# A change to a kernel

A Trainium2 kernel in raw Bass. Each change is traced through the code before it is run; then its result is given, and at the end why.

## The inputs

From the reference program:

~~~python
kernel_name = 'mk_xattn_seq_d1_seqx_r4_1eb0af'
~~~

The reference program's inputs, by name, type and shape:

~~~text
x: float32 [16, 128, 320]
ctx_768: float32 [16, 128, 192]
L0_xattn_Wq: float32 [320, 320]
L0_xattn_Wk: float32 [192, 320]
L0_xattn_Wv: float32 [192, 320]
L0_xattn_Wq_ca: float32 [4, 320]
L0_xattn_Wk_ca: float32 [192, 320]
L0_xattn_Wv_ca: float32 [192, 320]
L0_xattn_Wout: float32 [320, 320]
L0_xattn_b_out: float32 [320]
~~~

## The kernel

This version passes the check below. Parts that the changes do not touch are left out, as marked.

~~~python
from contextlib import ExitStack
import concourse.bass as bass
from concourse import mybir
F32 = mybir.dt.float32
F32R = mybir.dt.float32r
BF16 = mybir.dt.bfloat16
U32 = mybir.dt.uint32
ACT = mybir.ActivationFunctionType
ALU = mybir.AluOpType
AX = mybir.AxisListType
B, S, HID = 16, 128, 320
CAD, T = 192, 4
# ... lines 13 to 16 left out
PAIRS = B // 2
KC = 3 * D
NC = 3
PAD = KC * NC
HT = HEADS * T
TD = T - 1
HD = HEADS * TD
XW = 32
XP = 128
XC = 3
CP = 2
QW = NC * 128
# ... lines 29 to 34 left out
CA_PART = [0, 1, 2, 0, 1, 0]
MAX_COL = T * len(M_PART)
# ... lines 37 to 57 left out
class Ring:
    def __init__(self, prologue, first, mid, last, epilogue):
        self.lists = dict(prologue=prologue, first=first, mid=mid, last=last, epilogue=epilogue)
    def no(self, at, name):
        n = {k: len(v) for k, v in self.lists.items()}
        if at == "prologue":
            k = self.lists["prologue"].index(name)
            return k, k % 2
        if at == "epilogue":
            k = n["prologue"] + n["first"] + (PAIRS - 2) * n["mid"] + n["last"]
            k += self.lists["epilogue"].index(name)
            return k, k % 2
        k = self.lists[at.kind].index(name)
        if at.kind == "first":
            k += n["prologue"]
            return k, k % 2
        k += n["prologue"] + n["first"] - n["mid"]
        return at.lin(n["mid"], k), (n["mid"] * at.b + k) % 2
    def ago(self, at, name):
        if at.kind == "first":
            return self.no("prologue", name)
        mid, back = self.lists["mid"], len(self.lists["mid"]) - self.lists["mid"].index(name)
        assert mid[-back:] == self.lists["first"][-back:]
        start = len(self.lists["prologue"]) + len(self.lists["first"]) - len(mid)
        return at.lin(len(mid), start - back), (len(mid) * at.b + start - back) % 2
def of_a(end, front):
    return end * ["P3T"] + front * ["QM", "MT", "XG", "QT01", "V0", "V1"]
def of_d(end, front):
    out1 = end * ["out1"]
# ... lines 87 to 96 stand in the diff
              Wout, Wout_heads, masks_in, out):
    with ExitStack() as stack:
        def sb(name, shape, dt=F32):
            return stack.enter_context(nc.sbuf_tensor(name, shape, dt))
        def ps(name, dt=F32):
# ... lines 102 to 104 left out
        wq = sb("wq", [XP, XC, QW])
# ... lines 106 to 108 left out
        wv_ca = sb("wv_ca", [CAD // 2, 2, PAD])
        wout = sb("wout", [XP, XC, HID])
        wout_heads = sb("wout_heads", [KC, NC, HID])
# ... lines 112 to 117 left out
        zeros = sb("zeros", [128, XC * 2 * S])
# ... lines 119 to 121 left out
        caT = sb("caT", [CAD // 2, 2, B * T])
        caQ = sb("caQ", [S, B * T])
        ca_rest = sb("ca_rest", [S, B * T])
        ca_parts = sb("ca_parts", [S, 2, B * T], BF16)
        ca_stack = sb("ca_stack", [S, B, 4, 32], BF16)
        ca_rows = sb("ca_rows", [128, B, S], BF16)
# ... lines 128 to 130 left out
        ca_diff = sb("ca_diff", [CAD // 2, 2, B * TD])
        k2_blocks = sb("k2_blocks", [KC, NC, B, 3 * TD])
        v2_blocks = sb("v2_blocks", [KC, NC, B, HT])
        g_blocks = sb("g_blocks", [KC, NC, B, 3, HD])
        vw_parts = [sb(f"vw_part{i}", [128, B // 4, HID], F32R) for i in range(2)]
        vw_stack = sb("vw_stack", [128, B, HID], F32R)
# ... lines 137 to 163 left out
        scores3 = sb("scores3", [S, 2, HT])
# ... lines 165 to 175 left out
        bank_d = [ps("bank_d0"), ps("bank_d1")]
        cleared = sem("cleared")
        loaded_own = sem("loaded_own")
        loaded_wq = sem("loaded_wq")
        loaded_wqT = sem("loaded_wqT")
        loaded_ca = sem("loaded_ca")
        loaded_caT = sem("loaded_caT")
        loaded_wca = sem("loaded_wca")
        loaded_wv_ca = sem("loaded_wv_ca")
        loaded_wout = sem("loaded_wout")
        loaded_wh = sem("loaded_wh")
# ... lines 187 to 195 left out
        ca_split = sem("ca_split")
        w_parts = sem("w_parts")
# ... lines 198 to 207 left out
        bias_made = sem("bias_made")
# ... lines 209 to 211 left out
        d_filled = sem("d_filled")
# ... lines 213 to 224 left out
        inverted = sem("inverted")
# ... lines 226 to 234 left out
        def g_out(masked, src, r):
            wide = 3 * TD
            for j in range(3 if r < 2 else 2):
                masked(g_blocks[:, r, :, j, 0:2 * wide].rearrange("p b (c n) -> p c b n", c=2),
                       src[0:KC, 0:2 * B * wide].rearrange("p (c b n) -> p c b n", c=2, b=B),
                       hmask[:, 0, j, 0:1])
                last = masked(g_blocks[:, r, :, j, 2 * wide:HD],
                              src[0:KC, 2 * B * wide:2 * B * wide + B * 2 * TD]
                                  .rearrange("p (b n) -> p b n", b=B), hmask[:, 0, j, 0:1])
# ... lines 244 to 254 left out
        def _(sp):
            def load_x(row, par):
                sp.dma_start(x_sb[:, par], x[bass.ds(row, 2)].rearrange("b s h -> s b h")) \
                    .then_inc(loaded_x[par], 16)
            def load_xT(pair):
                sp.dma_start(xT[:].rearrange("p c n -> p (c n)"),
                             x_cols[bass.ds(pair, 1)].rearrange("o p n -> (o p) n")) \
                    .then_inc(loaded_xT, 16)
            def load_ctx(pair):
                sp.dma_start(ctxT[:].rearrange("p c n -> p (c n)"),
                             ctx_cols[bass.ds(pair, 1)].rearrange("o p n -> (o p) n")) \
                    .then_inc(loaded_ctx, 16)
            def load_xh(pair):
                sp.dma_start(x_h[:].rearrange("p c n -> p (c n)"),
                             x_heads[bass.ds(pair, 1)].rearrange("o p n -> (o p) n")) \
                    .then_inc(loaded_xh, 16)
# ... lines 271 to 283 stand in the diff
            load_xT(1)
            sp.wait_ge(ctx_split, CTX_SPLIT)
            load_ctx(1)
            sp.dma_start(wout[:], Wout).then_inc(loaded_wout, 16)
            sp.wait_ge(a_filled, RING_A.no(FIRST, "XGa")[0] + 1)
# ... lines 289 to 291 left out
            sp.wait_ge(d_drained, RING_D.no(FIRST, "VW3")[0] + 1)
            for slot, part in enumerate(VW_PART):
                for r in range(4):
                    sp.dma_start(
                        vw_stack[HT * slot:HT * slot + HT].bitcast(F32)
                            .rearrange("p (n s) h -> p n s h", s=4)[:, :, r, :],
                        vw_parts[part][HT * r:HT * r + HT].bitcast(F32)).then_inc(vw_stacked, 16)
            def fixed(value):
                return value if isinstance(value, int) else sp.snap(value)
            def body(at):
                more, ahead = at.kind != "last", at.a != 0 or at.b + 2 < PAIRS
                first = at.kind == "first"
                if not first:
                    before = [fixed(at.lin(2, b - 2)) for b in range(2)]
                    out_made = [fixed(RING_D.no(at, f"out{b}")[0] + 1) for b in range(2)]
                    if more:
                        row = fixed(at.lin(2, 2))
                if more and ahead:
# ... lines 310 to 312 left out
                    xg_made = fixed(RING_A.no(at, "XG")[0] + 1)
                if not first:
                    for b in range(2):
                        sp.wait_ge(d_drained, out_made[b])
# ... lines 317 to 319 left out
                if more and ahead:
                    sp.wait_ge(x_split, x_done)
                    load_xT(pair)
                    sp.wait_ge(ctx_split, ctx_done)
                    load_ctx(pair)
                    sp.wait_ge(a_filled, xg_made)
                    load_xh(pair)
            body(At(0, 0, 0, "first"))
            with sp.Fori(0, (PAIRS - 2) // 2 - 1) as j:
# ... lines 329 to 333 left out
            for b in range(2):
                sp.wait_ge(d_drained, RING_D.no("epilogue", f"out{b}")[0] + 1)
                store(b, B - 2 + b)
            for b in range(2):
                sp.wait_ge(out_free[b], 16 * (PAIRS + 1))
        @block.gpsimd
        def _(pool):
            gp = nc.gpsimd
            gp.memset(ident[:], 0.0).then_inc(made, 1)
            pool.wait_ge(made, 1)
            gp.affine_select(out=ident[:], in_=ident[:], compare_op=ALU.not_equal, fill=1.0, base=0,
                             pattern=[[-1, 128]], channel_multiplier=1).then_inc(made, 1)
            pool.wait_ge(made, 2)
            gp.tensor_copy(ident16[:], ident[:]).then_inc(made, 1)
            gp.memset(m_stack[:, :, :, MAX_COL:], 0.0).then_inc(made, 1)
            pool.wait_ge(made, 4)
            gp.memset(m_stack[:, :, 0:4, MAX_COL:MAX_COL + 3], 1.0).then_inc(made, 1)
            gp.memset(m_stack[:, :, 4:8, MAX_COL + 3:MAX_COL + 6], 1.0).then_inc(made, 1)
            gp.memset(zeros[:], 0.0).then_inc(zeroed, 1)
            gp.memset(xg[:, :, :, HD:HD + 1], 1.0)
            gp.memset(xg[:, :, :, HD + 1:], 0.0).then_inc(made, 1)
            pool.wait_ge(loaded_caT, 16)
            by_token = caT[:].rearrange("c r (b t) -> c r b t", t=T)
            for r in range(2):
                gp.tensor_tensor(ca_diff[:, r].rearrange("c (b t) -> c b t", t=TD),
                                 by_token[:, r, :, 1:T],
                                 by_token[:, r, :, 0:1].broadcast_to([CAD // 2, B, TD]),
# ... lines 361 to 389 stand in the diff
                gp.tensor_tensor(rest[:, :], src, parts[:, 0, :], ALU.subtract).then_inc(done, 1)
                pool.wait_ge(done, base + 2)
                gp.tensor_tensor(parts[:, 1, :], rest[:, :], zeros[:, 0:2 * HT], ALU.add) \
                    .then_inc(done, 1)
                pool.wait_ge(done, base + 3)
            def low(at, src, parts, per, done):
                pool.wait_ge(done, at.lin(per, per + 1))
                for c in range(per - 1):
                    gp.tensor_tensor(parts[1][:, c, :], src[:, c, :], parts[0][:, c, :],
                                     ALU.subtract).then_inc(done, 1)
            def stack_m(at):
                base = at.lin(9, 9)
                pool.wait_ge(a_drained, RING_A.no(at, "MT")[0] + 1)
                split(m[:, :], m_rest, m_parts, base, m_step)
                for slot, part in sorted(enumerate(M_PART), key=lambda sp: -sp[1]):
                    dst = m_stack[:, :, :, T * slot:T * slot + T].rearrange("k b h t -> k (b h) t")
                    src = (m_rest[:, :] if part == 2 else m_parts[:, part, :]) \
                        .rearrange("k (bh t) -> k bh t", t=T)
                    if part == 2:
                        less = m_parts[:, 1, :].rearrange("k (bh t) -> k bh t", t=T)
                        gp.tensor_tensor(dst, src, less, ALU.subtract).then_inc(m_step, 1)
                    else:
                        gp.tensor_copy(dst, src).then_inc(m_step, 1)
            def low_weight(w, parts, full, n):
                pool.wait_ge(w_high, n)
                gp.tensor_tensor(parts[:, full + 1:], w[:, 0:full], parts[:, 0:full], ALU.subtract) \
                    .then_inc(w_parts, 1)
                pool.wait_ge(w_parts, 2 * n - 1)
                gp.tensor_tensor(parts[64:XP, full], w[64:XP, full], parts[64:XP, full],
                                 ALU.subtract).then_inc(w_parts, 1)
                pool.wait_ge(w_parts, 2 * n)
# ... lines 421 to 424 left out
            def twice(b):
                gp.tensor_tensor(hs[:, b, HID:], hs[:, b, HID - 64:HID], zeros[:, 0:64], ALU.add) \
                    .then_inc(hs_twice, 1)
            def body(at):
                if at.kind != "last":
                    low(at, xT, xT_r, X_SPLIT, x_split)
                if at.kind != "first":
                    pool.wait_ge(d_drained, RING_D.ago(at, "PV3")[0] + 1)
# ... lines 433 to 438 left out
                pool.wait_ge(d_drained, RING_D.no(at, "PV2")[0] + 1)
                twice(0)
                if at.kind == "last":
                    pool.wait_ge(d_drained, RING_D.no(at, "PV3")[0] + 1)
# ... lines 443 to 445 left out
        def _(act):
            def copy(dst, src, scale=1.0):
                return nc.scalar.activation(dst, src, ACT.Copy, scale=scale)
            def piece(at, name):
# ... lines 450 to 463 stand in the diff
                        ins = nc.scalar.activation(
                            k2_blocks[:, :, :, TD * j:TD * j + TD],
                            src[0:KC, 0:NC * B * TD].rearrange("p (c b t) -> p c b t", c=NC, b=B),
                            ACT.Copy, scale=hmask[:, 0, j, 0:1])
                else:
                    ins = g_out(copy, src, int(name[1]))
                ins.then_inc(a_drained, 1)
            def front(at, name):
                par = 0 if at == "prologue" else 1 - at.par
                src = piece(at, name)
                if name == "MT":
                    ins = copy(m[:, :].rearrange("k (b n) -> k b n", b=4),
                               src[:, 0:2 * S].rearrange("k (b n) -> k b n", b=4)
                                   [:, :, M_AT:M_AT + M_N])
                elif name in ("XG", "XGa"):
                    ins = copy(xg[:, :, :, 0:HD], src[:, 0:2 * HEADS * HD]
                               .rearrange("k (b h n) -> k b h n", b=2, h=HEADS))
                elif name == "QT01":
                    ins = copy(qT[:, par, 0:2, :], src[:, :].rearrange("p (c n) -> p c n", c=2),
                               SCALE)
                elif name == "QM":
                    ins = copy(qT[:, par, 2, :], src[:, 0:2 * S], SCALE)
                ins.then_inc(a_drained, 1)
            def values(src, par, b):
                copy(v_sb[0:KEYS, par, b, :], src[0:KEYS, 0:HID]).then_inc(a_drained, 1)
            def values_before(at, b):
                n, bank = RING_A.ago(at, f"V{b}")
                act.wait_ge(a_filled, n + 1)
                values(bank_a[bank], at.par, b)
            def high_x(at):
                act.wait_ge(a_filled, RING_A.ago(at, "QT01")[0] + 1)
                act.wait_ge(loaded_xT, at.lin(16, 32))
                copy(xT_r[0][:], xT[:]).then_inc(x_split, 1)
            def high_ctx(at):
                values_made = RING_A.no(at, "V1a") if at.kind == "first" else RING_A.ago(at, "V1")
                act.wait_ge(a_filled, values_made[0] + 1)
                act.wait_ge(loaded_ctx, at.lin(16, 32))
                copy(ctxT_r[0][:], ctxT[:]).then_inc(ctx_split, 1)
            def high_hidden(at, b):
                if b == 0:
                    n, bank = RING_D.no(at, "hsT0")
# ... lines 505 to 509 left out
                copy(hsT_r[0][:, b], src[:, 0:XC * S].rearrange("p (c n) -> p c n", c=XC)) \
# ... lines 511 to 522 left out
                        last = nc.scalar.activation(
                            probs[:, h, 0:keys], scores[half][:, k * keys:(k + 1) * keys], ACT.Exp,
                            bias=neg_max[:, h:h + 1], accum_out=sums[:, par, h:h + 1])
                    last.then_inc(exped, 1)
            def ca_rows_out(n):
# ... lines 528 to 537 stand in the diff
            front("prologue", "QM")
            front("prologue", "MT")
            act.wait_ge(loaded_ctx, 16)
# ... lines 541 to 560 stand in the diff
            def exps3(at):
                act.wait_ge(less3_made, at.lin(1, 1))
                nc.scalar.activation(exp3[:], less3[:], ACT.Exp, scale=SCALE).then_inc(exp3_made, 1)
            def copy_probs3(at):
                src = piece(at, "P3T")
                copy(probs3T[:, :, :], src[:, 0:2 * S].rearrange("p (b n) -> p b n", b=2)) \
                    .then_inc(a_drained, 1)
            def copy_tiles(at, k):
                n, bank = RING_D.no(at, f"PV{k}")
                act.wait_ge(tiles_weighed, at.lin(2, k + 1))
                copy(by_tile[:, k, :], bank_d[bank][:, 0:2 * S]).then_inc(tiles_out, 1)
            def copy_turned(n):
                for half in range(2):
                    act.wait_ge(turned_full, n * 2 + (half + 1))
                    copy(probsT[0:KEYS, 4 * half:4 * half + 4, :],
# ... lines 576 to 591 left out
            def body(at):
# ... lines 593 to 600 left out
                if more:
                    copy_tiles(at, 1)
                    front(at, "QM")
                copy_turned(unit(at, 2))
                if more:
                    front(at, "MT")
# ... lines 607 to 609 left out
                if more:
                    front(at, "QT01")
# ... lines 612 to 615 left out
            for b in range(2):
                act.wait_ge(last_turned, b + 1)
                copy(hsT_r[0][:, b], scores[b][:, 0:XC * S].rearrange("p (c n) -> p c n", c=XC)) \
                    .then_inc(hs_high, 1)
        @block.vector
        def _(dve):
            v = nc.vector
            def copy(dst, src):
                return v.tensor_copy(dst, src)
            def piece(at, name):
                n, bank = RING_D.no(at, name)
                dve.wait_ge(d_filled, n + 1)
# ... lines 628 to 638 stand in the diff
                    .then_inc(wq_split, 1)
                v.tensor_tensor(wq_r[64:XP, XC - 1], wq[64:XP, XC - 1], wq_r[64:XP, XC - 1],
                                ALU.subtract).then_inc(wq_split, 1)
            def low_x():
                dve.wait_ge(x_split, 1)
                v.tensor_tensor(xT_r[1][:], xT[:], xT_r[0][:], ALU.subtract).then_inc(x_split, XC)
            def pick_ca(row):
                for j in range(4):
                    rows = slice(32 * j, 32 * j + 32)
                    copy(ca_now[rows, :, j, :], ca_rows[rows, bass.ds(row, 2), :])
            def extra_values():
                src = piece("prologue", "v2T")
                dve.wait_ge(loaded_own, 16)
                for c in range(NC):
                    rows = KC if c < NC - 1 else BIAS_ROW
                    ins = v.tensor_tensor(
                        v2_blocks[0:rows, c].rearrange("p b (h t) -> p b h t", h=HEADS),
                        src[0:rows, c * B * T:(c + 1) * B * T].rearrange("p (b t) -> p b t", b=B)
                            .unsqueeze(2).broadcast_to([rows, B, HEADS, T]),
# ... lines 658 to 664 stand in the diff
                                ALU.subtract).then_inc(d_drained, 1)
            def front(at, name):
                par = 0 if at == "prologue" else 1 - at.par
                src = piece(at, name)
                if name in ("KT01", "KT01a"):
                    copy(k_rows[:].rearrange("p c b k -> p (c b k)"), src[:, 0:4 * KEYS])
                    ins = v.tensor_scalar(k_rest[:].rearrange("p c b k -> p (c b k)"),
                                          src[:, 0:4 * KEYS], rest_mask, None, ALU.mult)
                elif name == "KT2":
                    ins = copy(k_last[:, par].rearrange("p b k -> p (b k)"), src[:, 0:2 * KEYS])
                else:
                    ins = copy(m_rows[:, :, :, :],
                               src[:, 0:2 * S].bitcast(BF16)
                                   .rearrange("p (b g n) -> p b g n", b=2, g=2))
                ins.then_inc(d_drained, 1)
# ... lines 680 to 685 left out
            def split_max(at, b):
                done, base = at.lin(8, 4 * b), at.lin(2, b)
                part = ca_stack[:, bass.ds(base, 1), :, MAX_COL:MAX_COL + 6] \
# ... lines 689 to 692 left out
                copy(part[:, :, :, :, 0], whole).then_inc(max_split, 1)
                dve.wait_ge(max_split, done + 1)
                v.tensor_tensor(rest, whole, part[:, :, :, :, 0], ALU.subtract) \
                    .then_inc(max_split, 1)
                dve.wait_ge(max_split, done + 2)
                copy(part[:, :, :, :, 1], rest).then_inc(max_split, 1)
                dve.wait_ge(max_split, done + 3)
                v.tensor_tensor(part[:, :, :, :, 2], rest, part[:, :, :, :, 1], ALU.subtract) \
                    .then_inc(max_split, 1)
            def place(at, b):
                dve.wait_ge(stack_turned, at.lin(2, b + 1))
                src = scores[0].bitcast(BF16)
                for j in range(4):
                    rows = slice(32 * j, 32 * j + 32)
                    last = copy(ca_less[rows, j, :], src[rows, 0:S])
                last.then_inc(placed, 1)
            def norm(at, k):
                n = unit(at, k)
                if k < 2:
                    src = piece(at, f"PV{k}")[:, 2 * S:4 * S] \
# ... lines 713 to 715 left out
                    v.tensor_tensor(by_head[:, k], src[:, :, 0:HD],
                                    recip[:, k, :].unsqueeze(2).broadcast_to([S, HEADS, HD]),
# ... lines 718 to 721 left out
                src = piece(at, f"PV{k}")
                dve.wait_ge(inverted, n + 1)
                v.tensor_tensor(hs[:, k - 2, 0:HID].rearrange("q (h d) -> q h d", h=HEADS),
                                src[:, 0:HID].rearrange("q (h d) -> q h d", h=HEADS),
                                recip[:, k % 2, :].unsqueeze(2).broadcast_to([S, HEADS, D]),
                                ALU.mult).then_inc(d_drained, 1)
            def over_heads(at, k):
                dve.wait_ge(d_drained, RING_D.no(at, f"PV{k}")[0] + 1)
                v.tensor_reduce(scores3[:, k, :].rearrange("q (h t) -> q h t", t=T)[:, :, 1:T],
                                by_head[:, k].rearrange("q g (h t) -> q h t g", t=TD),
                                AX.X, ALU.add).then_inc(scores3_made, 1)
            def softmax3_start(at):
                src = scores3[:].rearrange("q b (h t) -> q (b h) t", t=T)
# ... lines 735 to 737 left out
                v.tensor_tensor(less3[:], src,
                                max3[:].unsqueeze(2).broadcast_to([S, 2 * HEADS, T]),
                                ALU.subtract).then_inc(less3_made, 1)
            def softmax3_end(at):
                dve.wait_ge(exp3_made, at.lin(1, 1))
                v.tensor_reduce(sum3[:, 0, :], exp3[:], AX.X, ALU.add).then_inc(sum3_made, 1)
# ... lines 744 to 746 left out
                v.tensor_tensor(p3[:].rearrange("q b (h t) -> q (b h) t", t=T), exp3[:],
                                sum3[:, 1, :].unsqueeze(2).broadcast_to([S, 2 * HEADS, T]),
                                ALU.mult).then_inc(probs3_made, 1)
                dve.wait_ge(probs3_made, at.lin(3, 1))
                wide = p3[:].unsqueeze(2).broadcast_to([S, 2, 2, HT])
                copy(probs3[:, :, 0:2, :], wide).then_inc(probs3_made, 1)
                dve.wait_ge(probs3_made, at.lin(3, 2))
                v.tensor_tensor(probs3[:, :, 2:4, :], wide, probs3[:, :, 0:2, :],
                                ALU.subtract).then_inc(probs3_made, 1)
            def low_hidden(at, b):
                src = piece(at, "hsT0") if b == 0 else scores[1]
                dve.wait_ge(hs_high, at.lin(2, b - 1))
                v.tensor_tensor(hsT_r[1][:, b], src[:, 0:XC * S].rearrange("p (c n) -> p c n", c=XC),
                                hsT_r[0][:, b], ALU.subtract) \
                    .then_inc(d_drained if b == 0 else hidden_low, 1)
            def last_hidden(b):
                dve.wait_ge(hs_high, 2 * (PAIRS - 1) + b + 1)
                v.tensor_tensor(hsT_r[1][:, b],
                                scores[b][:, 0:XC * S].rearrange("p (c n) -> p c n", c=XC),
                                hsT_r[0][:, b], ALU.subtract).then_inc(last_low, 1)
            def finish(at, b, par):
                src = piece(at, f"out{b}")
# ... lines 769 to 774 left out
                v.tensor_tensor(out_sb[:, b, :], src[:, 0:HID], x_sb[:, par, b, :], ALU.add) \
                    .then_inc(d_drained, 1)
            def low_ctx():
                dve.wait_ge(ctx_split, 1)
                v.tensor_tensor(ctxT_r[1][:], ctxT[:], ctxT_r[0][:], ALU.subtract) \
                    .then_inc(ctx_split, CP)
            def stack_m():
                dve.wait_ge(a_drained, RING_A.no("prologue", "MT")[0] + 1)
                copy(m_parts[:, 0, :], m[:, :]).then_inc(m_step, 1)
                dve.wait_ge(m_step, 1)
                v.tensor_tensor(m_rest[:, :], m[:, :], m_parts[:, 0, :], ALU.subtract) \
                    .then_inc(m_step, 1)
                dve.wait_ge(m_step, 2)
                copy(m_parts[:, 1, :], m_rest[:, :]).then_inc(m_step, 1)
                dve.wait_ge(m_step, 3)
                wide = [t.rearrange("k (bh t) -> k bh t", t=T)
                        for t in (m_parts[:, 0, :], m_parts[:, 1, :], m_rest[:, :])]
                for slot, part in enumerate(M_PART):
                    dst = m_stack[:, :, :, T * slot:T * slot + T].rearrange("k b h t -> k (b h) t")
                    if part == 2:
# ... lines 795 to 806 stand in the diff
            maxima(0, S)
# ... lines 808 to 813 stand in the diff
                if not first:
# ... lines 815 to 820 stand in the diff
                place(at, 1)
                if first:
                    front(at, "KT01a")
                    norm(at, 0)
                if not first:
# ... lines 826 to 831 left out
                if first:
                    values_out(2)
                elif more:
                    front(at, "KT2")
                maxima(unit(at, 2), KEYS)
                if first:
                    values_out(3)
                    front(at, "KT2")
# ... lines 840 to 851 left out
                if more:
                    softmax3_end(at)
                    pick_ca(at.lin(2, 2))
                    front(at, "MsT")
# ... lines 856 to 869 left out
        def _(pe):
            mm = nc.tensor.matmul
            def fill_a(at, name):
                n, bank = RING_A.no(at, name)
                if not (isinstance(n, int) and n < 2):
                    pe.wait_ge(a_drained, n - 1)
                return bank_a[bank]
            def fill_d(at, name):
                n, bank = RING_D.no(at, name)
                if not (isinstance(n, int) and n < 2):
                    pe.wait_ge(d_drained, n - 1)
                return bank_d[bank]
            def got_a(at, name):
                pe.wait_ge(a_drained, RING_A.no(at, name)[0] + 1)
            def got_d(at, name):
                pe.wait_ge(d_drained, RING_D.no(at, name)[0] + 1)
            def turn(dst, src, rows, eye=None):
                return nc.tensor.transpose(dst, src, (ident if eye is None else eye)[0:rows, 0:rows])
            def passes(dst, steps, stationary, moving, first=True, last=True):
                for i, (w, half, c) in enumerate(steps):
                    ins = mm(dst, stationary(w, half, c), moving(w, half, c),
# ... lines 891 to 897 stand in the diff
                    last = project_ca(dst, wk_ca, ca_diff)
                else:
                    got_a("prologue", "k2T")
                    pe.wait_ge(loaded_wqT, 16)
                    r = int(name[1])
                    for c in range(NC):
                        rows, heads = (KC, 3) if c < 2 else (HID - 2 * KC, 2)
                        width = B * heads * TD
                        last = mm(dst[0:KC, c * B * 3 * TD:c * B * 3 * TD + width],
                                  wqT[0:rows, c, r * KC:(r + 1) * KC],
                                  k2_blocks[0:rows, c, :, 0:heads * TD], start=True, stop=True)
                last.then_inc(a_filled, 1)
# ... lines 910 to 914 left out
                                  w[:, r, c * KC:(c + 1) * KC], tokens[:, r, :],
                                  start=r == 0, stop=r == 1)
                return last
            def extra_values():
                pe.wait_ge(loaded_caT, 16)
# ... lines 920 to 927 stand in the diff
                for c in range(NC):
                    rows = KC if c < NC - 1 else BIAS_ROW + 1
                    last = mm(dst[:, 0:HID],
                              v2_blocks[0:rows, c, 4 * n:4 * n + 4, :].rearrange("p b n -> p (b n)"),
                              wout_heads[0:rows, c, :], start=c == 0, stop=c == NC - 1)
                last.then_inc(d_filled, 1)
            def turn_ca(n):
                pe.wait_ge(ca_split, 4 + len(CA_PART))
                dst = fill_a("prologue", f"CA{n}")
                for b in range(8):
                    last = turn(dst.bitcast(BF16)[:, b * S:(b + 1) * S],
                                ca_stack[:, 8 * n + b].rearrange("q j n -> q (j n)"), S, ident16)
                last.then_inc(a_filled, 1)
            def keep_warm(n):
                for i in range(n):
                    mm(scores[1][:, :], ca_less[:, 0, :],
                       ca_less[:, :, :].rearrange("p j q -> p (j q)"), start=True, stop=True)
            def front(at, name):
                own = at == "prologue" or name[-1] == "a"
                par = 0 if own else 1 - at.par
                split = (lambda per: per) if own else (lambda per: at.lin(per, 2 * per))
                a = any(name in names for names in RING_A.lists.values())
                dst = (fill_a if a else fill_d)(at, name)
                name = name.rstrip("a")
                if name in ("QM", "QT01"):
                    if name == "QM":
                        pe.wait_ge(x_split, split(X_SPLIT))
                    for i, q in enumerate((2,) if name == "QM" else (0, 1)):
# ... lines 956 to 969 left out
                elif name == "MT":
                    got_a(at, "QM")
                    for b in range(2):
                        last = turn(dst[:, b * S:(b + 1) * S], qT[:, par, 2, b * S:(b + 1) * S], S)
                elif name in ("KT01", "KT2"):
                    if name == "KT2":
                        pe.wait_ge(ctx_split, split(CTX_SPLIT))
                    for i, k in enumerate((0, 1) if name == "KT01" else (2,)):
# ... lines 978 to 1004 left out
            def turn_stack(at, b):
                pe.wait_ge(max_split, at.lin(8, 4 * b + 4))
                turn(scores[0].bitcast(BF16)[:, 0:S],
                     ca_stack[:, bass.ds(at.lin(2, b), 1)].rearrange("q o j n -> q (o j n)"),
                     S, ident16).then_inc(stack_turned, 1)
# ... lines 1010 to 1037 left out
            def weigh_tiles(at, k):
                n = unit(at, k)
                dst = fill_d(at, f"PV{k}")
# ... lines 1041 to 1047 left out
            def turn_tiles(at, k):
                pe.wait_ge(tiles_out, at.lin(2, k + 1))
                dst = bank_d[RING_D.no(at, f"PV{k}")[1]]
# ... lines 1051 to 1054 left out
            def weigh(at, k):
                b, keys = k % 2, KEYS
                dst = fill_d(at, f"PV{k}")
                for h in range(HEADS):
# ... lines 1059 to 1063 left out
                    if k == 3 and h == 2 and at.kind != "last":
                        turn_stack(at.next(), 0)
# ... lines 1066 to 1071 left out
            def turn_hidden(at, b):
                if b == 0:
                    dst, done = fill_d(at, "hsT0"), d_filled
# ... lines 1075 to 1082 left out
            def turn_probs3(at):
                dst = fill_a(at, "P3T")
# ... lines 1085 to 1089 left out
            def add_probs3(at, b, dst, **group):
                got_a(at, "P3T")
                pe.wait_ge(vw_stacked, 16 * 16)
                seq = B - 2 + b if at == "epilogue" else at.lin(2, b - 2)
                return mm(dst[:, 0:HID], probs3T[:, b, :],
                          vw_stack[:, bass.ds(seq, 1), :].rearrange("p g n -> p (g n)"), **group)
            def add_hidden(at, b, dst, first, last):
# ... lines 1097 to 1102 left out
                pe.wait_ge(w_parts, 6)
                for i, (w, half, c) in enumerate(X_PASSES):
                    ins = mm(dst[:, 0:HID], hsT_r[half][:, b, c, :], wout_r[:, w, :],
                             start=first and i == 0, stop=last and i == len(X_PASSES) - 1)
                    if b == 0 and i == 2 and at != "epilogue":
                        turn_stack(at, 1)
                    if b == 1 and i == 3 and at != "epilogue" and at.kind == "last":
                        turn_tiles(at, 1)
                return ins
            def project(at, b):
                dst = fill_d(at, f"out{b}")
                add_probs3(at, b, dst, start=True, stop=False)
                if b == 0:
# ... lines 1116 to 1159 stand in the diff
                front(at, "KT2")
            def later_part(at):
                more = at.kind != "last"
                scores_turned(at, 0)
                channel_scores(unit(at, 1), at, 1)
# ... lines 1165 to 1168 left out
                if more:
                    front(at, "KT2")
# ... lines 1171 to 1176 left out
            def body(at):
# ... lines 1178 to 1182 left out
                if more:
                    weigh_tiles(at, 1)
                    front(at, "QM")
# ... lines 1186 to 1189 left out
                if more:
                    front(at, "MT")
# ... lines 1192 to 1194 left out
                if more:
                    front(at, "QT01")
                    front(at, "MsT")
                weigh(at, 2)
                if more:
                    got_d(at, "MsT")
# ... lines 1201 to 1210 left out
            dst = fill_d("epilogue", "out0")
# ... lines 1212 to 1214 left out
            dst = fill_d("epilogue", "out1")
            add_probs3("epilogue", 1, dst, start=True, stop=False)
            add_hidden("epilogue", 1, dst, False, True).then_inc(d_filled, 1)
def kernel(**inputs):
# ... lines 1219 to 1223 left out
    def by_chunks(a, chunks, rows):
        full = np.zeros((chunks * rows,) + a.shape[1:], a.dtype)
# ... lines 1226 to 1234 left out
    def by_rows(a, extra):
        cols = np.zeros((a.shape[0], QW), a.dtype)
# ... lines 1237 to 1246 left out
    def wide(a):
        return np.concatenate([a, np.zeros((a.shape[0], PAD - HID), a.dtype)], 1)
    w = {name: inputs[f"L0_xattn_{name}"] for name in
         ("Wq", "Wk", "Wv", "Wq_ca", "Wk_ca", "Wv_ca", "Wout", "b_out")}
    x, ctx = inputs["x"], inputs["ctx_768"]
    ca = ctx[:, KEYS:].reshape(B * T, CAD).T
    picked = np.linspace(0, CAD - 1, S).astype(np.int64)
    heads_out = by_chunks(w["Wout"], NC, KC).copy()
    heads_out[BIAS_ROW, NC - 1] = w["b_out"]
    own = np.zeros((HID, HEADS, T), np.float32)
# ... lines 1257 to 1261 left out
    masks = np.zeros((128, NC * HEADS * T + 1), np.float32)
# ... lines 1263 to 1265 left out
    sent = {
# ... lines 1267 to 1271 left out
        "ca_picked": ca[picked],
        "Wq": twice(by_rows(w["Wq"], own_ca.reshape(HID, HT))),
        "WqT": by_chunks(wide(w["Wq"].T), NC, KC),
        "Wk": twice(by_rows(w["Wk"], None)),
        "Wv": twice(w["Wv"]),
        "Wk_ca": by_chunks(wide(w["Wk_ca"]), 2, CAD // 2),
        "Wv_ca": by_chunks(wide(w["Wv_ca"]), 2, CAD // 2),
        "Wout": twice(in_order(w["Wout"])),
        "Wout_heads": heads_out,
# ... lines 1281 to 1287 left out
    args.append(nc.dram_tensor("out_0", (B, S, HID), mb.dt.float32, kind="ExternalOutput").ap())
# ... lines 1289 to 1291 left out
~~~

## The check

Each version is built for the chip and then run in the instruction-level simulator with its race detector on. The run must end, and the outputs must be finite and agree with the reference within bounds. A version can fail by a data race, a semaphore race, a deadlock, NaN or inf, wrong values, a read of memory that it has not written, or a refusal by the build. The simulator fills memory that was never written with NaN and refuses most reads of bytes that still belong to an earlier tile.

## Change 1, to the kernel above

~~~diff
--- before.py
+++ after.py
@@ -87,10 +87,10 @@
     return (end * ["hsT0"] + ["PV0"] + end * ["out0"]
             + (["KT2"] + out1 + ["PV1", "KT01", "MsT"] if front else ["PV1"] + out1)
             + ["PV2", "PV3"])
-RING_A = Ring(["k2T", "CA0", "CA1", "QM", "MT", "G0", "QT01", "G1", "G2"],
-              ["XGa", "V0a", "V1a"] + of_a(0, 1), of_a(1, 1), of_a(1, 0), ["P3T"])
-RING_D = Ring(["v2T", "VW0", "MsT", "KT2"],
-              ["VW1", "KT01a", "PV0", "VW2", "VW3"] + of_d(0, 1)[1:], of_d(1, 1), of_d(1, 0),
+RING_A = Ring(["CA0", "CA1", "QM", "MT", "QT01", "k2T", "G0"],
+              ["G1", "G2", "V0a", "XGa", "V1a"] + of_a(0, 1), of_a(1, 1), of_a(1, 0), ["P3T"])
+RING_D = Ring(["MsT", "KT2", "v2T"],
+              ["VW0", "VW1", "KT01a", "PV0", "VW2", "VW3"] + of_d(0, 1)[1:], of_d(1, 1), of_d(1, 0),
               ["out0", "out1"])
 FIRST = At(0, 0, 0, "first")
 def attention(nc, x, x_cols, x_heads, ctx_cols, ca_cols, ca_picked, Wq, WqT, Wk, Wv, Wk_ca, Wv_ca,
@@ -271,13 +271,14 @@
             def store(b, row):
                 sp.dma_start(out[bass.ds(row, 1)].rearrange("b s h -> (b s) h"), out_sb[:, b, :]) \
                     .then_inc(out_free[b], 16)
+            load_xT(0)
+            sp.dma_start(wq[:, 2], Wq[:, 2]).then_inc(loaded_wq, 16)
             sp.dma_start(caT[:], ca_cols).then_inc(loaded_caT, 16)
-            sp.dma_start(wv_ca[:], Wv_ca).then_inc(loaded_wv_ca, 16)
             sp.dma_start(wk_ca[:], Wk_ca).then_inc(loaded_wca, 16)
-            load_xT(0)
-            sp.dma_start(wout_heads[:], Wout_heads).then_inc(loaded_wh, 16)
             load_ctx(0)
             sp.dma_start(wk[:], Wk).then_inc(loaded_wk, 16)
+            sp.dma_start(wv_ca[:], Wv_ca).then_inc(loaded_wv_ca, 16)
+            sp.dma_start(wout_heads[:], Wout_heads).then_inc(loaded_wh, 16)
             sp.dma_start(wv[:], Wv).then_inc(loaded_wv, 16)
             load_xh(0)
             sp.wait_ge(x_split, X_SPLIT)
@@ -361,29 +362,7 @@
                                  ALU.subtract).then_inc(ca_diff_made, 1)
             for b in range(2):
                 gp.memset(out_sb[:, b, 0:2], 0.0).then_inc(out_free[b], 16)
-            def stack_ca():
-                pool.wait_ge(loaded_ca, 16)
-                pool.wait_ge(ca_split, 1)
-                gp.tensor_tensor(ca_parts[:, 0, :], caQ[:, :], zeros[:, 0:B * T], ALU.add) \
-                    .then_inc(ca_split, 1)
-                pool.wait_ge(ca_split, 2)
-                gp.tensor_tensor(ca_rest[:, :], caQ[:, :], ca_parts[:, 0, :], ALU.subtract) \
-                    .then_inc(ca_split, 1)
-                pool.wait_ge(ca_split, 3)
-                gp.tensor_tensor(ca_parts[:, 1, :], ca_rest[:, :], zeros[:, 0:B * T], ALU.add) \
-                    .then_inc(ca_split, 1)
-                pool.wait_ge(ca_split, 4)
-                wide = [t.rearrange("q (b t) -> q b t", t=T).unsqueeze(2)
-                        .broadcast_to([S, B, 4, T])
-                        for t in (ca_parts[:, 0, :], ca_parts[:, 1, :], ca_rest[:, :])]
-                for slot, part in enumerate(CA_PART):
-                    dst = ca_stack[:, :, :, T * slot:T * slot + T]
-                    if part == 2:
-                        gp.tensor_tensor(dst, wide[2], wide[1], ALU.subtract).then_inc(ca_split, 1)
-                    else:
-                        gp.tensor_copy(dst, wide[part]).then_inc(ca_split, 1)
             pool.wait_ge(zeroed, 1)
-            stack_ca()
             def split(src, rest, parts, base, done):
                 gp.tensor_tensor(parts[:, 0, :], src, zeros[:, 0:2 * HT], ALU.add).then_inc(done, 1)
                 pool.wait_ge(done, base + 1)
@@ -450,14 +429,14 @@
                 n, bank = RING_A.no(at, name)
                 act.wait_ge(a_filled, n + 1)
                 return bank_a[bank]
+            act.dma_start(caQ[:, :], ca_picked).then_inc(loaded_ca, 16)
+            act.dma_start(wq[:, 0:2], Wq[:, 0:2]).then_inc(loaded_wq, 16)
             act.dma_start(masks[:], masks_in).then_inc(loaded_own, 16)
-            act.dma_start(caQ[:, :], ca_picked).then_inc(loaded_ca, 16)
-            act.dma_start(wq[:], Wq).then_inc(loaded_wq, 16)
             act.dma_start(wqT[:], WqT).then_inc(loaded_wqT, 16)
             def high_weight(w, parts, full):
                 copy(parts[:, 0:full + 1], w[:]).then_inc(w_high, 1)
             def setup(name):
-                src = piece("prologue", name)
+                src = piece("prologue" if name in RING_A.lists["prologue"] else FIRST, name)
                 if name == "k2T":
                     act.wait_ge(loaded_own, 16)
                     for j in range(3):
@@ -528,10 +507,9 @@
                 src = piece("prologue", f"CA{n}")
                 copy(ca_rows[:, 8 * n:8 * n + 8, :],
                      src.bitcast(BF16).rearrange("p (b q) -> p b q", b=8)).then_inc(a_drained, 1)
-            setup("k2T")
             act.wait_ge(loaded_xT, 16)
             copy(xT_r[0][:], xT[:]).then_inc(x_split, 1)
-            act.wait_ge(loaded_wq, 16)
+            act.wait_ge(loaded_wq, 32)
             copy(wq_r[:, 0:XC], wq[:]).then_inc(wq_split, 1)
             ca_rows_out(0)
             ca_rows_out(1)
@@ -541,20 +519,21 @@
             copy(ctxT_r[0][:], ctxT[:]).then_inc(ctx_split, 1)
             act.wait_ge(loaded_wk, 16)
             high_weight(wk, wk_r, CP - 1)
+            front("prologue", "QT01")
+            setup("k2T")
+            setup("G0")
             act.wait_ge(loaded_wv, 16)
             high_weight(wv, wv_r, CP - 1)
-            setup("G0")
-            front("prologue", "QT01")
-            setup("G1")
-            setup("G2")
             def first_part(at):
                 exps_turned(unit(at, 0))
+                setup("G1")
+                setup("G2")
+                values(piece(at, "V0a"), 0, 0)
                 front(at, "XGa")
+                values(piece(at, "V1a"), 0, 1)
                 copy_tiles(at, 0)
                 exps_turned(unit(at, 1))
-                values(piece(at, "V0a"), 0, 0)
                 high_x(at)
-                values(piece(at, "V1a"), 0, 1)
                 high_ctx(at)
                 act.wait_ge(loaded_wout, 16)
                 high_weight(wout, wout_r, XC - 1)
@@ -628,11 +607,31 @@
                 return bank_d[bank]
             bias_row = v2_blocks[BIAS_ROW:BIAS_ROW + 1, NC - 1]
             v.memset(ca_less[:].bitcast(U32), 0).then_inc(cleared, 1)
-            v.memset(scores3[:], 0.0)
-            v.memset(bias_row[:, :, T:], 0.0).then_inc(bias_made, 1)
-            v.memset(bias_row[:, :, 0:T], 1.0).then_inc(bias_made, 1)
+            v.memset(ca_stack[:, :, :, T * len(CA_PART):], 0.0).then_inc(ca_split, 1)
             v.memset(ca_now[:].bitcast(U32), 0)
-            v.memset(ca_stack[:, :, :, T * len(CA_PART):], 0.0).then_inc(ca_split, 1)
+            def stack_ca():
+                dve.wait_ge(loaded_ca, 16)
+                dve.wait_ge(ca_split, 1)
+                copy(ca_parts[:, 0, :], caQ[:, :]).then_inc(ca_split, 1)
+                dve.wait_ge(ca_split, 2)
+                v.tensor_tensor(ca_rest[:, :], caQ[:, :], ca_parts[:, 0, :], ALU.subtract) \
+                    .then_inc(ca_split, 1)
+                dve.wait_ge(ca_split, 3)
+                copy(ca_parts[:, 1, :], ca_rest[:, :]).then_inc(ca_split, 1)
+                dve.wait_ge(ca_split, 4)
+                wide = [t.rearrange("q (b t) -> q b t", t=T).unsqueeze(2)
+                        .broadcast_to([S, B, 4, T])
+                        for t in (ca_parts[:, 0, :], ca_parts[:, 1, :], ca_rest[:, :])]
+                for slot, part in enumerate(CA_PART):
+                    dst = ca_stack[:, :, :, T * slot:T * slot + T]
+                    if part == 2:
+                        v.tensor_tensor(dst, wide[2], wide[1], ALU.subtract).then_inc(ca_split, 1)
+                    else:
+                        copy(dst, wide[part]).then_inc(ca_split, 1)
+            def clear_rest():
+                v.memset(scores3[:], 0.0)
+                v.memset(bias_row[:, :, T:], 0.0).then_inc(bias_made, 1)
+                v.memset(bias_row[:, :, 0:T], 1.0).then_inc(bias_made, 1)
             def low_wq():
                 dve.wait_ge(wq_split, 1)
                 v.tensor_tensor(wq_r[:, XC:], wq[:, 0:XC - 1], wq_r[:, 0:XC - 1], ALU.subtract) \
@@ -658,7 +657,7 @@
                         hmask[0:rows, c].unsqueeze(1).broadcast_to([rows, B, HEADS, T]), ALU.mult)
                 ins.then_inc(d_drained, 1)
             def values_out(n):
-                src = piece("prologue" if n == 0 else FIRST, f"VW{n}")
+                src = piece(FIRST, f"VW{n}")
                 copy(vw_parts[0][:, n, :], src[:, 0:HID]).then_inc(vw_high, 1)
                 dve.wait_ge(vw_high, n + 1)
                 v.tensor_tensor(vw_parts[1][:, n, :], src[:, 0:HID], vw_parts[0][:, n, :],
@@ -795,12 +794,12 @@
                         v.tensor_tensor(dst, wide[2], wide[1], ALU.subtract).then_inc(m_step, 1)
                     else:
                         copy(dst, wide[part]).then_inc(m_step, 1)
-            extra_values()
+            stack_ca()
             low_x()
             low_wq()
-            values_out(0)
             dve.wait_ge(a_drained, RING_A.no("prologue", "CA1")[0] + 1)
             pick_ca(0)
+            clear_rest()
             stack_m()
             front("prologue", "MsT")
             low_ctx()
@@ -808,6 +807,7 @@
             split_max(FIRST, 0)
             place(FIRST, 0)
             front("prologue", "KT2")
+            extra_values()
             def body(at):
                 more, first = at.kind != "last", at.kind == "first"
                 maxima(unit(at, 1), S)
@@ -815,6 +815,7 @@
                     low_hidden(at, 0)
                 split_max(at, 1)
                 if first:
+                    values_out(0)
                     values_out(1)
                 elif more:
                     norm(at, 0)
@@ -891,7 +892,7 @@
                              start=first and i == 0, stop=last and i == len(steps) - 1)
                 return ins
             def setup(name):
-                dst = fill_a("prologue", name)
+                dst = fill_a("prologue" if name in RING_A.lists["prologue"] else FIRST, name)
                 if name == "k2T":
                     pe.wait_ge(loaded_wca, 16)
                     pe.wait_ge(ca_diff_made, 2)
@@ -920,8 +921,7 @@
                 pe.wait_ge(loaded_wv_ca, 16)
                 project_ca(fill_d("prologue", "v2T"), wv_ca, caT).then_inc(d_filled, 1)
             def values_out(n):
-                at = "prologue" if n == 0 else FIRST
-                dst = fill_d(at, f"VW{n}")
+                dst = fill_d(FIRST, f"VW{n}")
                 pe.wait_ge(loaded_wh, 16)
                 pe.wait_ge(bias_made, 2)
                 got_d("prologue", "v2T")
@@ -1116,44 +1116,46 @@
                     turn_tiles(at, 0)
                 add_hidden(at, b, dst, False, True).then_inc(d_filled, 1)
             pe.wait_ge(cleared, 1)
-            keep_warm(7)
-            extra_values()
-            setup("k2T")
+            keep_warm(10)
             pe.wait_ge(made, 3)
             turn_ca(0)
             turn_ca(1)
-            values_out(0)
+            keep_warm(6)
             pe.wait_ge(wq_split, 3)
             front("prologue", "QM")
+            keep_warm(2)
             front("prologue", "MT")
-            setup("G0")
+            front("prologue", "QT01")
             pe.wait_ge(made, 6)
             front("prologue", "MsT")
             got_d("prologue", "MsT")
             channel_scores(0, FIRST, 0)
-            front("prologue", "QT01")
-            turn_stack(FIRST, 0)
+            setup("k2T")
             pe.wait_ge(w_parts, 2)
             front("prologue", "KT2")
-            setup("G1")
-            setup("G2")
+            turn_stack(FIRST, 0)
+            extra_values()
+            setup("G0")
             def first_part(at):
                 scores_turned(at, 0)
                 channel_scores(unit(at, 1), at, 1)
+                setup("G1")
+                setup("G2")
+                values_out(0)
+                turn_stack(at, 1)
                 values_out(1)
-                got_a("prologue", "G2")
+                front(at, "KT01a")
+                pe.wait_ge(w_parts, 4)
+                front(at, "V0a")
+                got_a(at, "G2")
                 front(at, "XGa")
-                turn_stack(at, 1)
-                front(at, "KT01a")
+                front(at, "V1a")
                 pe.wait_ge(made, 7)
                 got_a(at, "XGa")
                 weigh_tiles(at, 0)
                 scores_turned(at, 1)
-                pe.wait_ge(w_parts, 4)
-                front(at, "V0a")
+                values_out(2)
                 turn_tiles(at, 0)
-                values_out(2)
-                front(at, "V1a")
                 got_d(at, "KT01a")
                 token_scores(at, 0)
                 values_out(3)
~~~

### Trace

1. Inventory in diff order.
- Rings: A's prologue becomes CA0, CA1, QM, MT, QT01, k2T, G0, and G1, G2, V0a, XGa, V1a open its first list. D's prologue becomes MsT, KT2, v2T, and VW0 opens its first list.
- SP loads: reordered, with `wq[:, 2]` loaded here.
- Pool: `stack_ca` removed.
- ACT: `wq[:, 0:2]` loaded, `loaded_wq` wait raised to 32; k2T, QT01, G0 to G2, V0a and V1a drains moved.
- DVE: gains `stack_ca` and `clear_rest`; `extra_values` and `values_out(0)` moved.
- PE: `setup` and `values_out` take new ring positions. There are more `keep_warm` matmuls, and the prologue and `first_part` are reordered. `values_out(2)` now precedes `turn_tiles(at, 0)`.

2. Do later ring numbers keep their parity? A was 9 + 9 = 18 and is 7 + 11 = 18. D loses one prologue entry and gains one first entry. `mid` is unchanged, so `no` and `ago` keep their values for later positions. This closes.

3. Can the split `wq` load be read early? The pieces `wq[:, 2]` and `wq[:, 0:2]` are disjoint and cover XC = 3. Each adds 16, and `act.wait_ge(loaded_wq, 32)` needs both in full. The Trainium skill's DMA page says only the full count means the data landed, and 32 is the full sum of the two. DVE's `low_wq` follows through `wq_split` >= 1.

4. Does `stack_ca` count correctly on DVE? The memset gives 1, the three split steps give 2, 3 and 4, and six slots give 10. `turn_ca` waits for `4 + len(CA_PART)` = 10. Each dependent step waits on the preceding count. The caQ read follows `loaded_ca` >= 16. All operands are SBUF, legal for DVE, and slot columns 0:24 are disjoint from the memset's 24:32. Closed.

5. Are the delayed clears early enough? `clear_rest` precedes DVE's `extra_values`. PE's `values_out` waits for `bias_made` >= 2 and v2T drained. The scores3 clear precedes `over_heads` in the body on the same DVE queue, and DVE's own wait for `m_step` >= 1 in `stack_m`, on a copy issued after the clear, lies between. The masks wait now sits in `extra_values`, before KT01a uses `rest_mask`; the printed KT2 and MsT drains use no mask. ACT's k2T has its own `loaded_own` wait.

6. Do the added `keep_warm` matmuls collide? They read ca_less after `cleared` and write scores[1]. The first DVE rewrite of ca_less, `place(FIRST, 0)`, waits for `stack_turned` from a later PE instruction. `channel_scores(0)` is later on PE too. The skill's tensor page gives program-order completion for matmuls. No conflict here.

7. A ring order by hand. PE fills CA0 0, CA1 1, QM 2, MT 3, QT01 4, k2T 5, G0 6, G1 7, G2 8, V0a 9, XGa 10, V1a 11. ACT drains in the same order. V0a waits for `a_drained` >= 8 (G1 done), XGa for 9 (G2 done), V1a for 10 (V0a done). ACT drains G1 after `exps_turned(unit 0)`, which needs the earlier `scores_turned`. `w_parts` 4 is fed by `high_weight(wv...)`, issued by ACT before `first_part`. No cycle appears.

8. D ring prologue by hand. MsT 0, KT2 1, v2T 2, VW0 3, VW1 4, KT01a 5, PV0 6, VW2 7, VW3 8. PE fills MsT, KT2, v2T, VW0, VW1, KT01a in that order, and DVE drains likewise. `turn_stack(at, 1)` waits for `max_split` 8, supplied by `split_max(at, 1)` before DVE's `values_out(0)`. `place(at, 1)` then gets `stack_turned` 2. No deadlock.

9. Does the swap of `values_out(2)` and `turn_tiles(at, 0)` preserve the order of `d_filled`? `piece(at, "PV0")` waits for `d_filled` >= 6 + 1 = 7. Six fills, MsT to KT01a, give 6. Which PE instruction gives 7?
- `weigh_tiles` takes PV0's bank, and ACT reads its columns 0:2S after `tiles_weighed`, copying them to by_tile with `tiles_out`.
- `turn_tiles` waits for `tiles_out` 1 and takes the same bank, 6 % 2 = 0.
- `norm(at, 0)` reads `[:, 2 * S:4 * S]`, the turned half, behind `piece`.

The closing increments of `weigh_tiles` and `turn_tiles` are left out. The only printed gate on that read is `d_filled`, so its seventh count must mark completion of the turned tiles. `project` agrees: `turn_tiles(at, 0)` runs before `add_hidden(...).then_inc(d_filled, 1)`, as the ring has PV0 before out0. In the last list PV1 stands before out1, and `turn_tiles(at, 1)` is called inside that `add_hidden`, again before out1's increment.

10. Follow the new PE order: `weigh_tiles(at, 0)`, `scores_turned(at, 1)`, `values_out(2)`, `turn_tiles(at, 0)`. VW2 is number 7, bank_d[1], and its fill waits for `d_drained` >= 6, KT01a drained. DVE does that in `front(at, "KT01a")` just before `norm(at, 0)`. The VW2 matmuls end with `last.then_inc(d_filled, 1)`, taking 6 to 7. DVE's PV0 wait passes on it.

11. Does anything else hold the read back? Before `norm(at, 0)` DVE has no printed wait on `tiles_out` or on the turned tiles. PE meanwhile has `turn_tiles` to issue, itself waiting for ACT's copy, and its writes to bank_d[0] are ordered after VW2, not before the DVE read. Formerly `turn_tiles` supplied 7 and VW2 supplied 8. Now DVE can read bank_d[0] while PE writes it. The skill's PSUM page makes a TensorE write beside a VectorE read of one bank and quadrant a collision. Lines 713 to 715 are left out; the printed text shows no other gate.

12. Are VW2's own data safe? DVE's VW2 wait is 8, now met by `turn_tiles`, later on PE than VW2, so that side holds. Count totals are unchanged, and neither VW2's fill (KT01a drained) nor `turn_tiles` (ACT's copy) waits for anything that comes behind it on PE, so no hang follows.

13. Forecast: ring numbering, loads, `stack_ca` and clears hold. The fault is the swapped pair: PV0's count 7 is met by VW2, leaving DVE's read of the turned tiles unordered against PE's write in bank_d[0]. That points to a data race before stale or NaN values would be compared. The remaining doubt is the left-out increment in `turn_tiles`.

Verdict before the run: it fails with a data race (chance of passing: 15 in 100).

### Result

The version failed with a data race.

~~~text
PsumBankConflict: PSUM bank conflict (core 0): DVE READ(bank_d0) and the earlier PE WRITE(bank_d0) both use PSUM bank 6, partitions 0-31, and nothing orders them: the earlier instruction is PE instruction #157 and engine DVE is only synchronized with PE instructions through #155.
Prior Instruction I-1843 :  PE Matmult out=[dt.float32@bank_d0_set+384:[[512, 128], [1, 128]]] in=[dt.float32@ident_set:[[128, 128], [1, 128]], dt.float32@by_tile_set+128:[[512, 128], [1, 128]]] start_tensor_calc=True stop_tensor_calc=True is_transpose=True tile_size=(128, 128) tile_position=(0, 0)  update:S[d_filled]++1
Current Instruction I-948 : DVE Reciprocal wait:S[d_filled]>=7 out=[dt.float32@recip_set:[[16, 128], [1, 8]]] in=[dt.float32@bank_d0_set+280:[[512, 128], [32, 8]]]  update:S[inverted]++1
~~~

## Trying a fix

Steps 9 to 11 found this: DVE's Reciprocal I-948 waits only for `d_filled` >= 7, which VW2 now supplies, while PE #157 still transposes into `bank_d0`. PE must issue `turn_tiles(at, 0)` before `values_out(2)`, restoring the order of PV0 and VW2 in RING_D.

~~~diff
--- before.py
+++ after.py
@@ -1155,6 +1155,6 @@
                 weigh_tiles(at, 0)
                 scores_turned(at, 1)
+                turn_tiles(at, 0)
                 values_out(2)
-                turn_tiles(at, 0)
                 got_d(at, "KT01a")
                 token_scores(at, 0)
~~~

With the swap, the last turned tile supplies count 7 and VW2 supplies 8, so the Reciprocal follows every transpose into `bank_d0`. `turn_tiles` needs ACT's `copy_tiles(at, 0)`, which depends on fills issued earlier and not on VW2, so no cycle appears. The other printed fills follow their rings. The remaining risk is a second fault in the moved setup or first part, where some waits are left out and the first stop could have hidden it. Chance of passing: 88 in 100.

The patched version passed the check.

The run confirms the order of PE's issue as the fault; the patched version was not run on a chip. The patch cures it: the turned tiles come before count 7, with no wait added. The lines of `turn_tiles` are left out; that a transpose of PV0's tiles carries the count is shown by the message. Given up is only the change's placing of VW2's matmuls ahead of the wait on `tiles_out`. The printed code shows no second place to mend.

## Why change 1 failed

`d_filled` counts fills without naming them, so the order in which PE's fills raise it at their ends must match the ring list from which `piece` computes its wait. That rule comes from the code. In the passing kernel `turn_tiles(at, 0)` came before `values_out(2)`, and so PV0's own transposes gave the count that `norm` awaits.

The message adds the bank rule, and the Trainium skill's "PSUM — Partial Sum Buffer" agrees: a TensorE write at the same time as a VectorE read of one bank and quadrant is a collision, and the read can return wrong data. A chip would also be exposed to a read of tiles not yet turned; not run.

The trace in hindsight. The forecast was right, by the right cause; steps 9 to 11 decided it and hold. Step 9 inferred the increment of `turn_tiles` from left-out lines; the message's `update:S[d_filled]++1` on the transpose settles that doubt. Step 11 rested on unseen lines of `norm`; the message names a Reciprocal with only the wait `S[d_filled]>=7`. The conclusions on ring A, the loads, `stack_ca`, the clears and the `keep_warm` matmuls are borne out for the simulator, since the patched version keeps all of them as the change made them and passes.

To carry over. When PE's fills are reordered under a shared counting semaphore, list which instruction supplies each count and compare that order with the ring list the reader's wait is computed from, including multi-step fills whose increment comes only at the end.
